# A change to a kernel

A Trainium2 kernel in raw Bass. Each change is traced through the code before it is run; then its result is given, and at the end why.

## The inputs

From the reference program:

~~~python
kernel_name = 'mk_xattn_seq_d2_seqx_r8_e5b3ff'
~~~

The reference program's inputs, by name, type and shape:

~~~text
x: float32 [8, 56, 256]
ctx_2048: float32 [8, 1500, 256]
mask_BxS2_bf1: bool [8, 1500]
L0_xattn_ln1_scale: float32 [256]
L0_xattn_ln1_offset: float32 [256]
L0_xattn_wq1: float32 [256, 2048]
L0_xattn_bq1: float32 [2048]
L0_xattn_wk1: float32 [256, 2048]
L0_xattn_bk1: float32 [2048]
L0_xattn_wv1: float32 [256, 2048]
L0_xattn_bv1: float32 [2048]
L0_xattn_wo1: float32 [2048, 256]
L0_xattn_bo1: float32 [256]
L0_xattn_bias_k1: float32 [1, 1, 16, 128]
L0_xattn_bias_v1: float32 [1, 1, 16, 128]
L0_xattn_ln2_scale: float32 [256]
L0_xattn_ln2_offset: float32 [256]
L0_xattn_wq2: float32 [256, 2048]
L0_xattn_bq2: float32 [2048]
L0_xattn_wk2: float32 [256, 2048]
L0_xattn_bk2: float32 [2048]
L0_xattn_wv2: float32 [256, 2048]
L0_xattn_bv2: float32 [2048]
L0_xattn_wo2: float32 [2048, 256]
L0_xattn_bo2: float32 [256]
L0_xattn_bias_k2: float32 [1, 1, 16, 128]
L0_xattn_bias_v2: float32 [1, 1, 16, 128]
L0_xattn_ln_mlp_scale: float32 [256]
L0_xattn_ln_mlp_offset: float32 [256]
L0_xattn_w_fc1: float32 [256, 1024]
L0_xattn_b_fc1: float32 [1024]
L0_xattn_w_fc2: float32 [1024, 256]
L0_xattn_b_fc2: float32 [256]
L1_xattn_Wq: float32 [256, 256]
L1_xattn_Wk: float32 [256, 256]
L1_xattn_Wv: float32 [256, 256]
L1_xattn_Wo: float32 [256, 256]
L1_xattn_ln_gamma: float32 [256]
L1_xattn_ln_beta: float32 [256]
L1_xattn_gate: float32 [1]
~~~

## The kernel

This version passes the check below. Parts that the changes do not touch are left out, as marked.

~~~python
from contextlib import ExitStack
import concourse.bass as bass
from concourse import mybir
ALU = mybir.AluOpType
ACT = mybir.ActivationFunctionType
F32 = mybir.dt.float32
F16 = mybir.dt.float16
BF16 = mybir.dt.bfloat16
U8 = mybir.dt.uint8
AX_X = mybir.AxisListType.X
B, Q, D, T, H, F = 8, 56, 256, 1500, 16, 1024
P = 128
DC = D // P
NQ = B * Q
R = H * Q
RT = R // P
TP = 125
# ... lines 18 to 22 left out
HPC = 4
WCH = H // HPC
L = 3
KD = 128
KA = D // H
HA = P // KA
AR = HA * Q
APAD = 4 * P
W_SCALE = 64.0
TOK_SCALE = 16.0
GROUP_A, GROUP_B = 4, 3
PIECES = 4
JP = NT // PIECES
EPS = 1e-5
QK_SCALE = KD ** -0.5 / W_SCALE ** 2
PROB_SCALE = 4096.0
# ... lines 39 to 51 left out
def build(nc, x_t, ctx_nat, ctx_t, mask, pack, vrows, a_scale, a_offset, gate, wq, wk, wv, wo, w1, w2, out):
    es = ExitStack()
    with es:
        def sb(name, shape, dt=F32):
            return es.enter_context(nc.sbuf_tensor(name, shape, dt))
        def sem(name):
            return es.enter_context(nc.semaphore(name))
        qc = sb("qc", [P, B, DC * R])
        qs16 = qc[:, :, :].bitcast(F16).rearrange("p b (s c r) -> p b s c r", s=2, c=DC)
        ctxT = sb("ctxT", [P, 2, 2, DC, T], F16)
        nat = sb("nat", [TP, 2, 2, NT, D], F16)
# ... lines 63 to 67 left out
        probT = arena[0:TP + 1, :].bitcast(F16).rearrange("p (s j r) -> p s j r", s=2, j=NT)
# ... lines 69 to 72 left out
        w16 = arena[:, at:2 * at].bitcast(F16).rearrange("p (k s n) -> p k s n", k=4, s=2)
        bvm = arena[0:H, 2 * at:2 * at + H * P].bitcast(F16).rearrange("p (s h k) -> p s h k", s=2, h=H)
        hT = arena[:, 2 * at:2 * at + DC * NQ].bitcast(F16).rearrange("p (s c n) -> p s c n", s=2, c=DC)
        hring = prob[:, :, :].rearrange("p i t -> p (i t)")[:, 0:4 * NQ].bitcast(F16)\
            .rearrange("p (k s n) -> p k s n", k=4, s=2)
        hid = prob[:, :, :].rearrange("p i t -> p (i t)")[:, 4 * NQ:6 * NQ].rearrange("p (k n) -> p k n", k=2)
        xc = prob[:, 0, 0:DC * NQ].rearrange("p (c n) -> p c n", c=DC)
        sq = prob[:, 1, 0:DC * NQ].rearrange("p (c n) -> p c n", c=DC)
        std = sb("std", [P, NQ])
# ... lines 82 to 84 left out
        bkd16 = sb("bkd16", [P, 2, 2, H], F16)
        bkm = sb("bkm", [P, 2, 2, H, H], F16)
        vr = sb("vr", [H, 2, 2, P])
        bvd = sb("bvd", [H, 2, P])
        bvd16 = vr[:, 0, :, :].rearrange("p i k -> p (i k)").bitcast(F16).rearrange("p (l s k) -> p l s k", l=2, s=2)
        small = sb("small", [P, 4 * NQ])
        tok16 = small[0:H, 0:NQ]
# ... lines 92 to 94 left out
        ptok = small[0:1, 2 * NQ:4 * NQ]
        ptok16 = small[0:H, NQ:2 * NQ]
        ptok_hl = tok16.bitcast(F16).rearrange("p (s n) -> p s n", s=2)
        ident = sb("ident", [P, P])
        dmean = sb("dmean", [P, P])
        selT = sb("selT", [P, 1], F16)
# ... lines 101 to 118 left out
        n0 = B * 2 * DC * APAD // 2
        qbd = flat[:, 0:n0].bitcast(F16).rearrange("p (b s c r) -> p b s c r", b=B, s=2, c=DC)
        keyT = flat[:, n0:n0 + 2 * DC * T].bitcast(F16).rearrange("p (i s c t) -> p i s c t", i=2, s=2, c=DC)
        aT = ctxT[:, 0, :, :, :]
        spare = ctxT[:, 1, :, :, :].rearrange("p s c t -> p (s c t)")
        wkv = spare[:, 0:4 * DC * D].rearrange("p (w s c e) -> p w s c e", w=2, s=2, c=DC)
# ... lines 125 to 132 stand in the diff
        TB = [es.enter_context(nc.psum_tensor(f"TB{i}", [P, 512], F32)) for i in range(2)]
        PV = [es.enter_context(nc.psum_tensor(f"PV{i}", [P, 512], F32)) for i in range(2)]
        M = es.enter_context(nc.psum_tensor("M", [P, 512], F32))
        QB = [S[0], S[1], PV[0], PV[1]]
# ... lines 137 to 150 left out
        xc_ready = sem("xc_ready")
        sq_ready = sem("sq_ready")
# ... lines 153 to 156 left out
        h_ready = sem("h_ready")
        x_ready = sem("x_ready")
# ... lines 159 to 168 left out
        m_mm = sem("m_mm")
        m_hi = sem("m_hi")
        m_lo = sem("m_lo")
        w_hi = sem("w_hi")
# ... lines 173 to 182 stand in the diff
        mask_term = sem("mask_term")
        score_ready = sem("score_ready")
        max_part = sem("max_part")
        negmax_ready = sem("negmax_ready")
# ... lines 187 to 229 left out
        chunks = []
        W_Q, W_O = [], []
        for l in range(2):
            W_Q.append(len(chunks))
            for n in range(2 * WCH):
                chunks.append(((wq, wk)[n % 2][l][n // 2], (qp_mm, DC * (H * l + HPC * (n // 2 + 1)))))
            W_O.append(len(chunks))
            for n in range(2 * WCH):
                chunks.append(((wv, wo)[n % 2][l][n // 2], (wo_mm, H * l + HPC * (n // 2 + 1))))
        W_KV = len(chunks)
        chunks += [(wk[2], None), (wv[2], None)]
        W_M = len(chunks)
        chunks += [((w1, w2)[n % 2][n // 2], ((f1_mm, f2_mm)[n % 2], 4 * (n // 2 + 1))) for n in range(4)]
        def split_of(i):
            n = i // 2
            w = chunks[n][0].shape[1] // 2
            part = slice(i % 2 * w, (i % 2 + 1) * w)
            if W_KV <= n < W_M:
                to = [wkv[:, n - W_KV, s, :, :].rearrange("p c e -> p (c e)")[:, part] for s in range(2)]
# ... lines 249 to 251 left out
        UB = [M, PV[1]]
        NFILL = PIECES * DC
        NKU = DC * NB
        NVU = NT // 2
        MU = NFILL + NKU + NVU
# ... lines 257 to 262 stand in the diff
                n, m = divmod(u - NFILL, DC)
                return keyT[:, par, half, m, n * CW:(n + 1) * CW], bank[:, 0:CW]
            c = 2 * (u - NFILL - NKU)
            return nat[:, par, half, c:c + 2, :].rearrange("p j d -> p (j d)"), bank[0:TP, :]
        def col(name, c):
            a = PACK[name] + c
            return pk[:, a:a + 1]
# ... lines 270 to 283 left out
        def group(l, grp):
            if l < 2:
                return (slice(0, GROUP_A * P) if grp == 0 else slice(GROUP_A * P, R)), DC * NT * 3
            return slice(grp * AR, (grp + 1) * AR), NT * 3
# ... lines 288 to 291 left out
        def _(sp):
            def weights(lo, hi):
                for n in range(lo, hi):
                    if n >= 4:
                        sp.wait_ge(w_lo, 2 * (n - 3))
                    src = chunks[n][0]
                    sp.dma_start(wring[:, n % 4, 0:src.shape[1]], src).then_inc(w_full[n % 4], 16)
            def piece(l, b, k, natural):
# ... lines 300 to 307 left out
                else:
# ... lines 309 to 311 left out
                    else:
                        sp.wait_ge(m_mm, MU * (b - 1) + SEQ.index(DC * k + DC - 1) + 1)
# ... lines 314 to 327 left out
            def token_row(l, b, par):
# ... lines 329 to 335 left out
                sp.dma_start(tokrow[0:1, par, :].rearrange("p (h q) -> p h q", h=H),
                             tok16[:, bass.ds(b * Q, Q)]).then_inc(tokrow_full[par], 16)
# ... lines 338 to 360 left out
            for l in range(L):
# ... lines 362 to 370 left out
                weights(W_O[l], W_O[l] + 4)
                for k in range(PIECES):
                    piece(l + 1, 0, k, l + 1 == 2)
                if l == 0:
                    weights(W_O[0] + 4, W_O[0] + 8)
                    for k in range(PIECES):
                        piece(1, 0, k, True)
                    weights(W_Q[1], W_Q[1] + 8)
                else:
# ... lines 380 to 383 left out
                    weights(W_O[1] + 4, len(chunks))
# ... lines 385 to 389 left out
        def _(pool):
# ... lines 391 to 411 left out
            def split(l, b, par, natural):
# ... lines 413 to 418 left out
                for k in range(PIECES):
# ... lines 420 to 431 left out
                    ins = nc.gpsimd.tensor_tensor(lo, src, hi, ALU.subtract)
                    ins.then_inc(stage_free, 1)
            link(nc.gpsimd.memset(hm[:, :], 1.0))
            link(nc.gpsimd.affine_select(out=hm[:, :], in_=hm[:, :], compare_op=ALU.is_ge, fill=0.0, base=0,
                                         pattern=[[-KA, HA]], channel_multiplier=1))
            link(nc.gpsimd.affine_select(out=hm[:, :], in_=hm[:, :], compare_op=ALU.is_ge, fill=0.0, base=KA - 1,
                                         pattern=[[KA, HA]], channel_multiplier=-1))
            nc.gpsimd.tensor_scalar(hms[:, :], hm[:, :], 1.0 / PROB_SCALE, None, ALU.mult).then_inc(const_ready, 1)
            def normalise(b):
# ... lines 441 to 444 left out
                for i, src in enumerate((mu, rstd)):
# ... lines 446 to 448 left out
                for k in range(PIECES):
                    pool.wait_ge(stage_full[k], 16 * slot_uses(2, b, True))
                    apart(pool)
                    for j in range(JP):
                        c = k * JP + j
                        ins = nc.gpsimd.tensor_scalar(stageN[:, k, j, :], stageN[:, k, j, :], mrb[:, 0, c:c + 1],
                                                      mrb[:, 1, c:c + 1], ALU.subtract, ALU.mult)
# ... lines 456 to 458 left out
                    nc.gpsimd.tensor_tensor(stageN[:, k, :, :], stageN[:, k, :, :], bc[0], ALU.mult)\
                        .then_inc(norm_step, 1)
                    pool.wait_ge(norm_step, base + 3 + 2 * k)
                    nc.gpsimd.tensor_tensor(stageN[:, k, :, :], stageN[:, k, :, :], bc[1], ALU.add)\
# ... lines 463 to 470 left out
            for l in range(L):
                first = 0
                if l == 0:
                    prepare(0, 0, 0)
                    prepare(0, 1, 1)
                    first = 2
                if l == 2:
                    prepare(2, 0, 0)
                    prepare(2, 1, 1)
                    first = 2
                with pool.Fori(first, B - 1, 2) as b:
# ... lines 482 to 492 left out
        def _(pe):
            def mm(o, a, c, start, stop, skip=False):
                return nc.tensor.matmul(o, a, c, start=start, stop=stop, skip_group_check=skip)
            def layer_norm(n, x_count):
                if n == 0:
                    pe.wait_ge(const_ready, 1)
                    pe.wait_ge(in_x, 16)
                else:
                    pe.wait_ge(x_ready, x_count)
                for c in range(DC):
                    ins = mm(S[2][:, 0:NQ], dmean[:, :], xT[:, c, :], c == 0, c == DC - 1)
                ins.then_inc(mean_ready, 1)
                pe.wait_ge(sq_ready, n + 1)
                for j in range(NQ // QP):
                    for c in range(DC):
                        ins = mm(S[0][0:QP, j:j + 1], sq[:, c, j * QP:(j + 1) * QP], dmean[:, 0:1], c == 0, c == DC - 1)
                ins.then_inc(var_ready, 1)
                pe.wait_ge(rs_ready, n + 1)
                for j in range(NQ // QP):
                    ins = mm(S[1][:, j * QP:(j + 1) * QP], std[0:QP, 4 + j:5 + j].broadcast_to([QP, P]),
                             ident[0:QP, 0:QP], True, True)
                ins.then_inc(rs_row, 1)
            PASSES = ((0, 0), (0, 1), (1, 0))
            def weights_in(n, half=1):
                pe.wait_ge(w_lo, 2 * n + half + 1)
                return w16[:, n % 4, :, :]
            def mm3(o, a, c, start, stop):
                for n, (i, j) in enumerate(PASSES):
# ... lines 521 to 533 stand in the diff
                def through_keys(h):
                    w = weights_in(W_Q[l] + h // HPC * 2 + 1).rearrange("p s (j n) -> p s j n", j=HPC)
                    pe.wait_ge(q_lo, H * l + h + 1)
                    q = lambda i: hring[:, h % 4, i, :]
# ... lines 538 to 554 left out
            def scores(l, b, s, par, first):
                g = B * l + b
                t = RT * g + s
                if first and s == 0:
# ... lines 559 to 565 stand in the diff
                    else:
                        pe.wait_ge(m_lo, MU * b + SEQ.index(NFILL + NKU - 1) + 1)
                bb = bass.ds(b, 1)
                for c in range(NB):
                    if l < 2 and not (first and s == 0):
                        pe.wait_ge(exp_done, 3 * t + c - 2)
                    if l == 2 and not (first and s == 0):
# ... lines 573 to 576 left out
                    for d in ds:
                        for qi, ci in ((0, 0), (0, 1), (1, 0)):
# ... lines 579 to 581 left out
                            else:
                                r0 = s * P - d * (R - APAD)
                                q = qbd[:, bb, qi, d, r0:r0 + P]
# ... lines 585 to 593 left out
            def turn(l, t, tpar, f, W):
# ... lines 595 to 599 left out
                bank = TB[(3 * tpar + f) % 2]
# ... lines 601 to 605 left out
            def average(l, b, par, grp, lo, hi):
# ... lines 607 to 609 left out
                if lo == 0:
                    pe.wait_ge(pt_lo, 3 * (RT * g + (GROUP_A if grp == 0 else RT)))
                    if grp == 0:
                        if l < 2:
                            pe.wait_ge(stage_free, 8 * g + 8)
                        else:
                            pe.wait_ge(m_lo, MU * b + MU)
# ... lines 617 to 639 left out
            def unit(b, par, at):
                if not (isinstance(b, int) and b == 0 and at < 2):
                    pe.wait_ge(m_lo, MU * b + at - 1)
                u, o = SEQ[at], UB[at % 2]
                if u < NFILL:
                    k, c = divmod(u, DC)
                    if c == 0:
                        pe.wait_ge(a_ready, 4 * b + k + 1)
                    for j in range(JP):
                        ins = nc.tensor.transpose(o[:, j * TP:(j + 1) * TP], stageN[:, k, j, c * P:(c + 1) * P],
                                                  ident[0:TP, 0:TP])
                elif u < NFILL + NKU:
                    n, m = divmod(u - NFILL, DC)
                    i = 0
                    for d in range(DC):
                        for wi, ai in ((0, 0), (0, 1), (1, 0)):
                            ins = mm(o[:, 0:CW], wkv[:, 0, wi, d, m * P:(m + 1) * P],
                                     aT[:, ai, d, n * CW:(n + 1) * CW], i == 0, i == 3 * DC - 1)
                            i += 1
                else:
                    for j in range(2):
                        c = 2 * (u - NFILL - NKU) + j
                        i = 0
                        for d in range(DC):
                            for wi, ai in ((0, 0), (1, 0), (0, 1)):
                                ins = mm(o[0:TP, j * D:(j + 1) * D], aT[:, ai, d, c * TP:(c + 1) * TP],
                                         wkv[:, 1, wi, d, :], i == 0, i == 3 * DC - 1)
                                i += 1
                ins.then_inc(m_mm, 1)
            def attention(l):
                W = TP + 1 if l < 2 else TP
                def body(b, par, first, last):
                    t0 = RT * (B * l + b)
                    for s in range(RT):
                        scores(l, b, s, par, first)
                        prev = s > 0 or not first
                        if prev:
# ... lines 677 to 683 stand in the diff
                        if work is not None:
                            grp, part, parts, back = work
                            n = group(l, grp)[1]
                            lo, hi = part * n // parts, (part + 1) * n // parts
                            mid = lo + (hi - lo) * 2 // 3
                        if work is None or (first and back):
# ... lines 690 to 696 left out
                        for u in units[2:3]:
                            unit(b + 1, 1 - par, u)
                    if last:
# ... lines 700 to 706 left out
            def output_projection(l):
                pe.wait_ge(avg_ready, 4 * B * (l + 1))
                def head(h):
# ... lines 710 to 713 left out
                    o = TB[h % 2][:, 0:NQ]
                    for c in range(DC):
                        w = weights_in(W_O[l] + h // HPC * 2, c).rearrange("p s (c n) -> p s c n", c=DC)
                        mm3(o, lambda i: w[:, i, c, j * KD:(j + 1) * KD], lambda i: qs16[:, :, i, c, h * Q:(h + 1) * Q],
# ... lines 718 to 722 left out
                def out(h):
                    w = weights_in(W_O[l] + h // HPC * 2 + 1).rearrange("p s (j n) -> p s j n", j=HPC)
# ... lines 725 to 730 left out
                head(1)
                for h in range(H):
                    if h + 2 < H:
# ... lines 734 to 740 stand in the diff
                    if f >= 2:
# ... lines 742 to 747 stand in the diff
                def out(f):
                    w = weights_in(W_M + f // 4 * 2 + 1).rearrange("p s (j n) -> p s j n", j=4)
                    pe.wait_ge(f1_lo, f + 1)
# ... lines 751 to 760 left out
            layer_norm(0, 0)
# ... lines 762 to 764 left out
            layer_norm(1, DC)
# ... lines 766 to 768 left out
            pe.wait_ge(w_lo, 2 * W_M)
            pe.wait_ge(x_ready, 2 * DC)
            for u in range(MU // 2):
                unit(0, 0, u)
            layer_norm(2, 2 * DC)
# ... lines 774 to 785 stand in the diff
                for c in range(DC):
                    ins = mm(PV[m][:, 0:NQ], wqo[:, 1, c, m * P:(m + 1) * P], attnT[:, c, :], c == 0, c == DC - 1)
                ins.then_inc(wo_mm, 1)
        @block.scalar
        def _(act):
# ... lines 791 to 796 stand in the diff
                act.wait_ge(var_ready, n + 1)
                nc.scalar.activation(std[0:QP, 0:4], S[0][0:QP, 0:4], ACT.Sqrt, bias=epsc[0:QP, :])\
                    .then_inc(std_ready, 1)
                for c in range(DC):
                    act.wait_ge(xn_ready, DC * n + c + 1)
                    nc.scalar.activation(hT[:, 0, c, :], xc[:, c, :], ACT.Identity,
                                         bias=col(f"ln_offset{n}", c)).then_inc(h_hi, 1)
            def weights_high(i):
                n = i // 2
                act.wait_ge(w_full[n % 4], 16 * (n // 4 + 1))
                if n >= 4 and not W_KV <= n < W_M and chunks[n - 4][1]:
                    act.wait_ge(*chunks[n - 4][1])
                raw, hi, _ = split_of(i)
                nc.scalar.activation(hi, raw, ACT.Copy, scale=W_SCALE).then_inc(w_hi, 1)
            def query_projection(l):
                for h in range(H + 1):
                    if h < H:
# ... lines 814 to 816 left out
                        nc.scalar.activation(hring[:, h % 4, 0, :], TB[h % 2][:, 0:NQ], ACT.Identity,
                                             bias=col(("bq", l), h)).then_inc(q_hi, 1)
                    if h + 4 < 4 * WCH:
                        weights_high(2 * W_Q[l] + h + 4)
                    if h > 0:
                        for c in range(DC):
                            n = DC * (H * l + h - 1) + c
                            act.wait_ge(qp_mm, n + 1)
                            o = qs16[:, :, 0, c, (h - 1) * Q:h * Q]
                            nc.scalar.activation(o, QB[n % 4][:, 0:NQ].rearrange("p (b q) -> p b q", b=B),
                                                 ACT.Copy, scale=QK_SCALE).then_inc(qp_hi, 1)
                table(ACT.Exp)
                act.wait_ge(tok_scores, l + 1)
                nc.scalar.activation(tok16, M[0:H, 0:NQ], ACT.Copy, scale=QK_SCALE).then_inc(tok16_ready, 1)
            def exponentiate(l, t, tp, c, first):
                i = tp % 2
                w = CW + 1 if l < 2 and c == NB - 1 else CW
                if c == 0:
                    act.wait_ge(negmax_ready, t + 1)
                    if l < 2 and not first:
# ... lines 837 to 839 left out
                nc.scalar.activation(o, src, ACT.Exp, bias=nmax[:, i, :],
                                     accum_out=sum3[:, i, c:c + 1]).then_inc(exp_done, 1)
            def high_half(l, g, t, tp, s, f, W, fresh):
# ... lines 843 to 848 left out
                src = TB[(3 * tp + f) % 2][0:W, :].rearrange("p (j r) -> p j r", j=TPB)
                nc.scalar.activation(o, src, ACT.Copy).then_inc(pt_hi, 1)
            def store_average(l, b, k):
# ... lines 852 to 854 left out
                r0, r1 = (0, GROUP_A * P) if grp == 0 else (GROUP_A * P, R)
                o = qs16[:, bass.ds(b, 1), 0, d, r0:r1].rearrange("p b r -> p (b r)")
                nc.scalar.activation(o, PV[k % 2][:, 0:r1 - r0], ACT.Copy, scale=1.0 / PROB_SCALE)\
                    .then_inc(avg_hi, 1)
            def move_average(b, grp):
# ... lines 860 to 863 left out
                nc.scalar.activation(picked, PV[0][:, 0:AR], ACT.Copy).then_inc(avg_moved, 1)
            def store_token(l, b, grp):
# ... lines 866 to 869 left out
                r0, r1 = (0, GROUP_A * P) if grp == 0 else (GROUP_A * P, R)
                nc.scalar.activation(ptok[:, r0:r1], M[0:1, 0:r1 - r0], ACT.Copy,
                                     scale=TOK_SCALE / PROB_SCALE).then_inc(ptok_evac, 1)
                if grp == 1:
                    act.wait_ge(ptok_evac, 2 * g + 2)
                    act.dma_start(ptok16[:, bass.ds(b * Q, Q)],
                                  ptok[0:1, :].rearrange("p (h q) -> p h q", h=H)).then_inc(ptok_moved, 16)
            def unit_high(b, par, at):
                u = SEQ[at]
                act.wait_ge(m_mm, MU * b + at + 1)
                if u < NFILL:
                    k, c = divmod(u, DC)
                    o, src, scale = aT[:, 0, c, k * JP * TP:(k + 1) * JP * TP], UB[at % 2][:, 0:JP * TP], 1.0
                else:
                    o, src = unit_out(par, at, 0)
                    scale = 1.0 / W_SCALE
                nc.scalar.activation(o, src, ACT.Copy, scale=scale).then_inc(m_hi, 1)
            def mask_row(b, par):
                act.wait_ge(mask_full, 16 * b + 16)
                nc.scalar.activation(maskb[:, par, :], mask8[:, :], ACT.Copy, accum_out=anym[:, 0:1])\
                    .then_inc(mask_sum, 1)
                act.wait_ge(mask_term, 4 * b + 4)
                nc.scalar.activation(maskb[:, par, :], mask8[:, :], ACT.Identity, scale=MASKED,
                                     bias=anym[:, 3:4]).then_inc(mask_ready, 1)
            def attention(l):
                W = TP + 1 if l < 2 else TP
                def body(b, par, first, last):
                    t0 = RT * (B * l + b)
                    for s in range(RT):
# ... lines 899 to 905 stand in the diff
                                high_half(l, B * l + b - (s == 0), t0 + s - 1, tp, ps, f, W, start or
                                          (l == 2 and first))
                            for u in units[f - 1:f] if f else []:
                                unit_high(b + 1, 1 - par, u)
                            exponentiate(l, t0 + s, RT * par + s, f, start and s < 2)
                        if prev:
                            high_half(l, B * l + b - (s == 0), t0 + s - 1, tp, ps, 2, W, start or
                                      (l == 2 and first))
                        if l == 2:
                            if s == 5 and not last:
                                mask_row(b + 1, 1 - par)
                            for u in units[2:3]:
                                unit_high(b + 1, 1 - par, u)
                            if s in (0, 3) and not first:
                                move_average(b - 1, s // 3)
                            continue
                        if s == 0 and not first:
# ... lines 923 to 925 left out
                        if s == 2 and not first:
                            store_average(l, b - 1, 2)
                        if s == 3 and not first and l < 2:
                            store_token(l, b - 1, 1)
                        if s == 4 and not first:
# ... lines 931 to 933 left out
                    if last:
# ... lines 935 to 948 left out
            def output_projection(l):
                for i in range(2):
                    weights_high(2 * W_O[l] + i)
                act.wait_ge(ptok_moved, 16 * B * (l + 1))
                nc.scalar.activation(ptok_hl[:, 0, :], ptok16, ACT.Copy).then_inc(ptok_hi, 1)
                for i in range(2, 4):
                    weights_high(2 * W_O[l] + i)
                for h in range(H):
                    act.wait_ge(ah_mm, H * l + h + 1)
                    if h >= 4:
# ... lines 959 to 966 stand in the diff
            layer_norm(0)
            act.wait_ge(bq_scaled, 1)
# ... lines 969 to 992 stand in the diff
                    act.wait_ge(f1_lo, f - 1)
                nc.scalar.activation(hid[:, f % 2, :], TB[f % 2][:, 0:NQ], ACT.Gelu, scale=1.0 / W_SCALE,
                                     bias=col("b_fc1", f)).then_inc(f1_act, 1)
# ... lines 996 to 1008 stand in the diff
            def layer_norm(n, meanwhile=()):
# ... lines 1010 to 1018 stand in the diff
                nc.vector.reciprocal(std[0:QP, 4:8], std[0:QP, 0:4]).then_inc(rs_ready, 1)
                dve.wait_ge(rs_row, n + 1)
                for c in range(DC):
                    nc.vector.scalar_tensor_tensor(xc[:, c, :], xc[:, c, :], col(f"ln_scale{n}", c), S[1][:, 0:NQ],
# ... lines 1023 to 1031 stand in the diff
                nc.vector.scalar_tensor_tensor(lo, raw, W_SCALE, hi, ALU.mult, ALU.subtract).then_inc(w_lo, 1)
            def head_low(h, ready, n, bias, done):
                dve.wait_ge(ready, n)
                nc.vector.scalar_tensor_tensor(hring[:, h % 4, 1, :], TB[h % 2][:, 0:NQ], bias, hring[:, h % 4, 0, :],
                                               ALU.add, ALU.subtract).then_inc(done, 1)
            def query_projection(l):
                for h in range(H + 1):
                    if h < H:
                        head_low(h, q_hi, H * l + h + 1, col(("bq", l), h), q_lo)
                    if h + 4 < 4 * WCH:
                        weights_low(2 * W_Q[l] + h + 4)
                    if h > 0:
                        for c in range(DC):
                            n = DC * (H * l + h - 1) + c
                            dve.wait_ge(qp_hi, n + 1)
                            hi, lo = (qs16[:, :, i, c, (h - 1) * Q:h * Q] for i in range(2))
                            nc.vector.scalar_tensor_tensor(
                                lo, QB[n % 4][:, 0:NQ].rearrange("p (b q) -> p b q", b=B), QK_SCALE, hi,
                                ALU.mult, ALU.subtract).then_inc(qp_lo, 1)
                for c in range(DC):
                    ins = nc.vector.tensor_scalar(xT[:, c, :], xT[:, c, :], col(f"bo{l}", c), None, ALU.add)
                ins.then_inc(x_biased, 1)
            def average_low(l, b, k):
# ... lines 1055 to 1057 left out
                r0, r1 = (0, GROUP_A * P) if grp == 0 else (GROUP_A * P, R)
                hi, lo = (qs16[:, bass.ds(b, 1), i, d, r0:r1].rearrange("p b r -> p (b r)") for i in range(2))
                nc.vector.scalar_tensor_tensor(lo, PV[k % 2][:, 0:r1 - r0], 1.0 / PROB_SCALE, hi,
                                               ALU.mult, ALU.subtract).then_inc(avg_ready, 1)
            def output_projection(l):
                for i in range(2):
                    weights_low(2 * W_O[l] + i)
                dve.wait_ge(ptok_hi, l + 1)
                nc.vector.tensor_tensor(ptok_hl[:, 1, :], ptok16, ptok_hl[:, 0, :], ALU.subtract).then_inc(ptok_lo, 1)
                for i in range(2, 4):
# ... lines 1068 to 1075 stand in the diff
                dve.wait_ge(score_ready, 3 * t + c + 1)
                if l < 2:
                    nc.vector.tensor_reduce(mx3[:, i, c:c + 1], S[c][:, 0:w], AX_X, ALU.max).then_inc(max_part, 1)
                else:
# ... lines 1080 to 1082 left out
                    nc.vector.tensor_tensor_reduce(
                        out=prob[:, i, c * CW:(c + 1) * CW], in0=S[c][:, 0:CW],
                        in1=maskb[:, par, c * CW:(c + 1) * CW], scale=1.0, scalar=-3.0e38,
                        op0=ALU.add, op1=ALU.max, accum_out=mx3[:, i, c:c + 1]).then_inc(max_part, 1)
# ... lines 1087 to 1091 left out
            def normalise(l, t, tp):
# ... lines 1093 to 1095 left out
                nc.vector.tensor_reduce(rsum[:, i, 0:1], sum3[:, i, 0:NB], AX_X, ALU.add).then_inc(sum_ready, 1)
# ... lines 1097 to 1099 left out
                nc.vector.tensor_scalar(prob[:, i, 0:w], prob[:, i, 0:w], rsum[:, i, 1:2], PROB_SCALE,
                                        ALU.mult, ALU.mult).then_inc(probs_ready, 1)
            def low_half(t, tp, s, f, W):
                dve.wait_ge(pt_hi, 3 * t + f + 1)
                hi, lo = (probT[0:W, i, f * TPB:(f + 1) * TPB, s * P:(s + 1) * P] for i in range(2))
                src = TB[(3 * tp + f) % 2][0:W, :].rearrange("p (j r) -> p j r", j=TPB)
                nc.vector.tensor_tensor(lo, src, hi, ALU.subtract).then_inc(pt_lo, 1)
            def unit_low(b, par, at):
                u = SEQ[at]
                dve.wait_ge(m_hi, MU * b + at + 1)
                if u < NFILL:
                    k, c = divmod(u, DC)
                    hi, lo = (aT[:, i, c, k * JP * TP:(k + 1) * JP * TP] for i in range(2))
                    nc.vector.tensor_tensor(lo, UB[at % 2][:, 0:JP * TP], hi, ALU.subtract).then_inc(m_lo, 1)
                else:
                    hi, src = unit_out(par, at, 0)
                    lo, _ = unit_out(par, at, 1)
                    nc.vector.scalar_tensor_tensor(lo, src, 1.0 / W_SCALE, hi, ALU.mult, ALU.subtract)\
                        .then_inc(m_lo, 1)
            def pick_average(b, grp):
                n = 2 * b + grp + 1
                heads = picked.rearrange("p (h q) -> p h q", h=HA)
                dve.wait_ge(avg_moved, n)
                nc.vector.tensor_tensor(heads, heads, hms[:, :].unsqueeze(2).broadcast_to([P, HA, Q]), ALU.mult)\
                    .then_inc(picked_ready, 1)
                dve.wait_ge(picked_ready, n)
                nc.vector.tensor_reduce(attnT[:, grp, bass.ds(b * Q, Q)], heads.rearrange("p h q -> p q h"),
                                        AX_X, ALU.add).then_inc(avg_ready, 1)
# ... lines 1128 to 1133 left out
            def mask_term_of(b):
                dve.wait_ge(mask_sum, b + 1)
                base = 4 * b
                nc.vector.tensor_scalar(anym[:, 1:2], anym[:, 0:1], 1.0, 1.0, ALU.min, ALU.subtract)\
                    .then_inc(mask_term, 1)
                dve.wait_ge(mask_term, base + 1)
                nc.vector.tensor_scalar(anym[:, 2:3], anym[:, 1:2], 3.0e38, 4.0, ALU.mult, ALU.mult)\
                    .then_inc(mask_term, 1)
                dve.wait_ge(mask_term, base + 2)
                nc.vector.tensor_scalar(anym[:, 1:2], anym[:, 2:3], 0.0, -MASKED, ALU.mult, ALU.add)\
# ... lines 1144 to 1146 left out
            def attention(l):
                W = TP + 1 if l < 2 else TP
                def body(b, par, first, last):
                    t0 = RT * (B * l + b)
# ... lines 1151 to 1157 stand in the diff
                            maxima(l, t0 + s, RT * par + s, c, par)
                        row_maximum(l, t0 + s, RT * par + s)
                        if prev:
                            low_half(t0 + s - 1, tp, (s - 1) % RT, 0, W)
                            low_half(t0 + s - 1, tp, (s - 1) % RT, 1, W)
                        for u in units[0:2]:
                            unit_low(b + 1, 1 - par, u)
# ... lines 1165 to 1167 left out
                        if l == 2 and not last and s == 5:
                            mask_term_of(b + 1)
                        for u in units[2:3]:
                            unit_low(b + 1, 1 - par, u)
                        if l == 2 and not first and s in (1, 4):
                            pick_average(b - 1, s // 4)
                        if l < 2 and s % 2 == 0 and not (first and s < 6):
                            average_low(l, b if s == 6 else b - 1, (s // 2 + 1) % 4)
                        if l == 1 and not last and 2 <= s < 6:
                            context_stats(b + 1, s - 2)
                    if last:
# ... lines 1179 to 1189 left out
            def add_output(l):
# ... lines 1191 to 1195 left out
                for c in range(DC):
# ... lines 1197 to 1199 left out
                    nc.vector.scalar_tensor_tensor(xT[:, c, :], PV[c][:, 0:NQ], sc, xT[:, c, :],
                                                   ALU.mult, ALU.add).then_inc(x_ready, 1)
            dve.wait_ge(in_pack, 32)
            for l in range(2):
                a, c = PACK["bias_k", l], PACK["bk", l]
                ins = nc.vector.tensor_tensor(bkd[:, l, :], pk[:, a:a + H], pk[:, c:c + H], ALU.subtract)
            nc.vector.tensor_tensor(bvd[:, :, :], vr[:, :, 0, :], vr[:, :, 1, :], ALU.subtract).then_inc(bd_step, 1)
            dve.wait_ge(bd_step, 1)
            nc.vector.tensor_scalar(bkd16[:, :, 0, :], bkd[:, :, :], W_SCALE, None, ALU.mult)
            nc.vector.tensor_scalar(bvd16[:, :, 0, :], bvd[:, :, :], W_SCALE / TOK_SCALE, None, ALU.mult)\
                .then_inc(bd_step, 1)
            dve.wait_ge(bd_step, 2)
            nc.vector.scalar_tensor_tensor(bkd16[:, :, 1, :], bkd[:, :, :], W_SCALE, bkd16[:, :, 0, :],
                                           ALU.mult, ALU.subtract).then_inc(bkd_ready, 1)
            nc.vector.scalar_tensor_tensor(bvd16[:, :, 1, :], bvd[:, :, :], W_SCALE / TOK_SCALE, bvd16[:, :, 0, :],
                                           ALU.mult, ALU.subtract).then_inc(bvd_ready, 1)
            layer_norm(0, range(2 * W_Q[0], 2 * W_Q[0] + 4))
            for l in range(2):
                for n in ("bq", "bv"):
                    v = pk[:, PACK[n, l]:PACK[n, l] + H]
                    ins = nc.vector.tensor_scalar(v, v, W_SCALE, None, ALU.mult)
            ins.then_inc(bq_scaled, 1)
            query_projection(0)
# ... lines 1223 to 1229 stand in the diff
            attention(1)
            def ln_link(ins, n):
                ins.then_inc(ln_step, 1)
# ... lines 1233 to 1235 left out
            ln_link(nc.vector.tensor_tensor(mu[:, :], st[:, :, 1], st[:, :, 4], ALU.add), 1)
            ln_link(nc.vector.tensor_tensor(stt[:, 1, :], st[:, :, 1], st[:, :, 4], ALU.subtract), 2)
            ln_link(nc.vector.tensor_tensor(stt[:, 0, :], st[:, :, 2], st[:, :, 5], ALU.add), 3)
            ln_link(nc.vector.scalar_tensor_tensor(stt[:, 1, :], stt[:, 1, :], D / 4.0, stt[:, 1, :],
                                                   ALU.mult, ALU.mult), 4)
            nc.vector.tensor_scalar(mu[:, :], mu[:, :], 0.5, None, ALU.mult)
            nc.vector.tensor_tensor(stt[:, 0, :], stt[:, 0, :], stt[:, 1, :], ALU.add).then_inc(ln_step2, 1)
            dve.wait_ge(ln_step2, 1)
            ln_link(nc.vector.tensor_scalar(stt[:, 0, :], stt[:, 0, :], 1.0 / D, None, ALU.mult), 5)
            dve.wait_ge(sd_ready, 1)
# ... lines 1246 to 1260 stand in the diff
            for f in range(FC):
                dve.wait_ge(f1_act, f + 1)
                if f >= 4:
# ... lines 1264 to 1266 left out
                nc.vector.tensor_tensor(hring[:, f % 4, 1, :], hid[:, f % 2, :], hring[:, f % 4, 0, :],
                                        ALU.subtract).then_inc(f1_lo, 1)
            mask_term_of(0)
            nc.vector.memset(qbd[:, :, :, 0, AR:APAD], 0.0)
            nc.vector.memset(qbd[:, :, :, 1, 0:APAD - AR], 0.0)
            dve.wait_ge(f2_mm, FC)
            dve.wait_ge(x_biased, 3)
# ... lines 1274 to 1290 stand in the diff
_L1 = "L1_xattn_"
def kernel(**inputs):
    import numpy as np
# ... lines 1294 to 1303 left out
    def by_model_rows(w):
        return w.reshape(DC, P, WCH, -1).transpose(2, 1, 0, 3).reshape(WCH, P, -1)
    def by_head_rows(w):
        return w.reshape(WCH, HPC, -1, D).transpose(0, 2, 1, 3).reshape(WCH, w.shape[0] // H, -1)
# ... lines 1308 to 1337 left out
    by_layer = {n: [args.pop(f"{n}{l}") for l in range(L)] for n in ("wq", "wk", "wv", "wo")}
# ... lines 1339 to 1341 left out
    return np.ascontiguousarray(got.transpose(2, 1, 0).reshape(B, Q, D))
~~~

## The check

Each version is built for the chip and then run in the instruction-level simulator with its race detector on. The run must end, and the outputs must be finite and agree with the reference within bounds. A version can fail by a data race, a semaphore race, a deadlock, NaN or inf, wrong values, a read of memory that it has not written, or a refusal by the build. The simulator fills memory that was never written with NaN and refuses most reads of bytes that still belong to an earlier tile. The race detector takes semaphore waits and drains, with what follows from them, as order. Queue order serves between TensorE's matmuls and transposes, except in the row-tile case below; on another engine it does not order a compute instruction's write after an earlier compute instruction's read, whatever the distance. It also counts as data races, when nothing orders them, two engines on one PSUM bank and 32-partition quadrant, reads included; two matmuls from different row tiles of one tiling mode into one bank and quadrant; and two Pool instructions in which different Q7 cores both read or both write the same 16 partitions, the cores being counted from each operand's start partition. A wait on an engine's compute instruction covers its earlier compute instructions. Most reads of SBUF or PSUM bytes last written under another tensor's name are refused, padding included.

## Change 1, to the kernel above

~~~diff
--- before.py
+++ after.py
@@ -125,8 +125,7 @@
         wqo = spare[:, 4 * DC * D:8 * DC * D].bitcast(F32).rearrange("p (w c e) -> p w c e", w=2, c=DC)
         attnT = small[:, 0:DC * NQ].rearrange("p (c n) -> p c n", c=DC)
         picked = small[:, DC * NQ:DC * NQ + AR]
-        qf = small[:, 3 * NQ:4 * NQ]
-        qhl = std[:, :].bitcast(F16).rearrange("p (s n) -> p s n", s=2)
+        qhl = small[:, 2 * NQ:4 * NQ].bitcast(F16).rearrange("p (m s n) -> p m s n", m=2, s=2)
         hm = sb("hm", [P, HA])
         hms = sb("hms", [P, HA])
         S = [es.enter_context(nc.psum_tensor(f"S{i}", [P, 512], F32)) for i in range(NB)]
@@ -173,10 +172,8 @@
         w_lo = sem("w_lo")
         in_qo = sem("in_qo")
         aq_mm = sem("aq_mm")
-        aq_f = sem("aq_f")
         aq_hi = sem("aq_hi")
         aq_lo = sem("aq_lo")
-        qbd_half = sem("qbd_half")
         qbd_ready = sem("qbd_ready")
         picked_ready = sem("picked_ready")
         mask_sum = sem("mask_sum")
@@ -257,6 +254,10 @@
         UNITS = [[0, 1], [2, 3, 4], [8, 9, 5], [6, 10, 7], [11, 12, 14], [13, 15, 16], [17, 18, 19]]
         SEQ = [u for units in UNITS for u in units]
         UNITS_AT = [[SEQ.index(u) for u in units] for units in UNITS]
+        EARLY_STEPS = 3
+        EARLY = sum(len(units) for units in UNITS[:EARLY_STEPS])
+        def units_at(l, s, first, last):
+            return [] if l < 2 or last or (first and s < EARLY_STEPS) else UNITS_AT[s]
         def unit_out(par, at, half):
             u, bank = SEQ[at], UB[at % 2]
             if u < NFILL + NKU:
@@ -521,13 +522,14 @@
                     ins = mm(o, a(i), c(j), start and n == 0, stop and n == 2)
                 return ins
             def query_projection(l):
-                pe.wait_ge(h_ready, l + 1)
                 def query(h):
                     if l > 0 or h >= 2:
                         pe.wait_ge(q_lo, H * l + h - 1)
                     j = h % HPC
                     for c in range(DC):
                         w = weights_in(W_Q[l] + h // HPC * 2, c).rearrange("p s (c n) -> p s c n", c=DC)
+                        if h == 0:
+                            pe.wait_ge(h_ready, DC * l + c + 1)
                         ins = mm3(TB[h % 2][:, 0:NQ], lambda i: w[:, i, c, j * KD:(j + 1) * KD],
                                   lambda i: hT[:, i, c, :], c == 0, c == DC - 1)
                     ins.then_inc(q_mm, 1)
@@ -559,7 +561,7 @@
                     if l < 2:
                         pe.wait_ge(qp_lo, DC * H * (l + 1))
                     else:
-                        pe.wait_ge(qbd_ready, 1)
+                        pe.wait_ge(qbd_ready, 2 * DC)
                 if s == 0:
                     if l < 2:
                         pe.wait_ge(stage_free, 8 * g + 4)
@@ -677,7 +679,7 @@
                             tp = RT * par + s - 1 if s > 0 else RT * (1 - par) + RT - 1
                             turn(l, t0 + s - 1, tp, 0, W)
                             turn(l, t0 + s - 1, tp, 1, W)
-                        units = UNITS_AT[s] if l == 2 and not last else []
+                        units = units_at(l, s, first, last)
                         for u in units[0:2]:
                             unit(b + 1, 1 - par, u)
                         work = pv_part(l, s)
@@ -734,7 +736,6 @@
                         head(h + 2)
                     out(h)
             def mlp():
-                pe.wait_ge(h_ready, 3)
                 pe.wait_ge(m_lo, MU)
                 def hidden(f):
                     w = weights_in(W_M + f // 4 * 2).rearrange("p s (c n) -> p s c n", c=DC)
@@ -742,6 +743,8 @@
                         pe.wait_ge(f1_act, f - 1)
                     j = f % 4
                     for c in range(DC):
+                        if f == 0:
+                            pe.wait_ge(h_ready, 2 * DC + c + 1)
                         ins = mm3(TB[f % 2][:, 0:NQ], lambda i: w[:, i, c, j * P:(j + 1) * P],
                                   lambda i: hT[:, i, c, :], c == 0, c == DC - 1)
                     ins.then_inc(f1_mm, 1)
@@ -774,12 +777,16 @@
             for u in range(MU // 2, MU):
                 unit(0, 0, u)
             mlp()
+            for u in range(2):
+                unit(1, 1, u)
             pe.wait_ge(x_ready, 3 * DC)
             pe.wait_ge(in_qo, 32)
             for m in range(DC):
                 for c in range(DC):
                     ins = mm(TB[m][:, 0:NQ], wqo[:, 0, c, m * P:(m + 1) * P], xT[:, c, :], c == 0, c == DC - 1)
                 ins.then_inc(aq_mm, 1)
+            for u in range(2, EARLY):
+                unit(1, 1, u)
             attention(2)
             pe.wait_ge(avg_ready, 8 * B + 2 * B)
             for m in range(DC):
@@ -791,6 +798,10 @@
             def table(f):
                 nc.scalar.activation(warm[:, :], epsc[:, :], f)
             def layer_norm(n):
+                for c in range(DC):
+                    act.wait_ge(xc_ready, DC * n + c + 1)
+                    ins = nc.scalar.activation(sq[:, c, :], xc[:, c, :], ACT.Square)
+                ins.then_inc(sq_ready, 1)
                 if n == 0:
                     act.wait_ge(const_ready, 1)
                 table(ACT.Sqrt)
@@ -899,7 +910,7 @@
                         prev = s > 0 or not first
                         tp = RT * par + s - 1 if s > 0 else RT * (1 - par) + RT - 1
                         ps = (s - 1) % RT
-                        units = UNITS_AT[s] if l == 2 and not last else []
+                        units = units_at(l, s, first, last)
                         start = first and l == 0
                         for f in range(NB):
                             if prev and f < 2:
@@ -959,8 +970,7 @@
                         act.wait_ge(wo_mm, H * l + h - 3)
                     nc.scalar.activation(hring[:, h % 4, 0, :], TB[h % 2][:, 0:NQ], ACT.Identity,
                                          bias=col(("bv", l), h)).then_inc(ah_hi, 1)
-                    if h + 4 < 4 * WCH:
-                        weights_high(2 * W_O[l] + h + 4)
+                    weights_high(2 * W_O[l] + h + 4)
             act.wait_ge(in_pack, 32)
             for i in range(4):
                 weights_high(2 * W_Q[0] + i)
@@ -969,24 +979,20 @@
             query_projection(0)
             attention(0)
             output_projection(0)
-            for i in range(4):
-                weights_high(2 * W_Q[1] + i)
             layer_norm(1)
             query_projection(1)
             attention(1)
             act.wait_ge(ln_step, 5)
             nc.scalar.activation(rstd[:, :], stt[:, 0, :], ACT.Sqrt, bias=epsc[0:TP, :]).then_inc(sd_ready, 1)
             output_projection(1)
-            for i in range(2 * W_KV, 2 * W_M):
-                weights_high(i)
             for u in range(MU // 2):
                 unit_high(0, 0, u)
             layer_norm(2)
-            for u in range(MU // 2, MU):
+            table(ACT.Gelu)
+            for n, u in enumerate(range(MU // 2, MU)):
                 unit_high(0, 0, u)
-            table(ACT.Gelu)
-            for i in range(2 * W_M, 2 * len(chunks)):
-                weights_high(i)
+                if n < 2 * (len(chunks) - W_M):
+                    weights_high(2 * W_M + n)
             for f in range(FC):
                 act.wait_ge(f1_mm, f + 1)
                 if f >= 2:
@@ -996,13 +1002,23 @@
             mask_row(0, 0)
             act.wait_ge(in_aud, 48)
             nc.scalar.activation(tg[:, 1:2], tg[:, 0:1], ACT.Tanh).then_inc(tg_ready, 1)
+            table(ACT.Exp)
+            for u in range(2):
+                unit_high(1, 1, u)
             for m in range(DC):
                 act.wait_ge(aq_mm, m + 1)
-                if m > 0:
-                    act.wait_ge(qbd_half, 1)
-                nc.scalar.activation(qf, TB[m][:, 0:NQ], ACT.Copy, scale=KA ** -0.5).then_inc(aq_f, 1)
-                act.wait_ge(aq_f, m + 1)
-                nc.scalar.activation(qhl[:, 0, :], qf, ACT.Copy).then_inc(aq_hi, 1)
+                nc.scalar.activation(qhl[:, m, 0, :], TB[m][:, 0:NQ], ACT.Copy, scale=KA ** -0.5).then_inc(aq_hi, 1)
+            early = list(range(2, EARLY))
+            for m in range(DC):
+                act.wait_ge(aq_hi, m + 1)
+                for j in range(HA):
+                    r0 = j * Q + m * (APAD - AR)
+                    ins = nc.scalar.activation(qbd[:, :, 0, m, r0:r0 + Q],
+                                               qhl[:, m, 0, :].rearrange("p (b q) -> p b q", b=B), ACT.Copy,
+                                               scale=hm[:, j:j + 1])
+                    if j % 2 and early:
+                        unit_high(1, 1, early.pop(0))
+                ins.then_inc(qbd_ready, 1)
             attention(2)
         @block.vector
         def _(dve):
@@ -1010,9 +1026,7 @@
                 dve.wait_ge(mean_ready, n + 1)
                 for c in range(DC):
                     ins = nc.vector.tensor_tensor(xc[:, c, :], xT[:, c, :], S[2][:, 0:NQ], ALU.subtract)
-                ins.then_inc(xc_ready, 1)
-                dve.wait_ge(xc_ready, n + 1)
-                nc.vector.tensor_tensor(sq, xc, xc, ALU.mult).then_inc(sq_ready, 1)
+                    ins.then_inc(xc_ready, 1)
                 for i in meanwhile:
                     weights_low(i)
                 dve.wait_ge(std_ready, n + 1)
@@ -1023,9 +1037,8 @@
                                                    ALU.mult, ALU.mult).then_inc(xn_ready, 1)
                 for c in range(DC):
                     dve.wait_ge(h_hi, DC * n + c + 1)
-                    ins = nc.vector.scalar_tensor_tensor(hT[:, 1, c, :], xc[:, c, :], col(f"ln_offset{n}", c),
-                                                         hT[:, 0, c, :], ALU.add, ALU.subtract)
-                ins.then_inc(h_ready, 1)
+                    nc.vector.scalar_tensor_tensor(hT[:, 1, c, :], xc[:, c, :], col(f"ln_offset{n}", c),
+                                                   hT[:, 0, c, :], ALU.add, ALU.subtract).then_inc(h_ready, 1)
             def weights_low(i):
                 dve.wait_ge(w_hi, i + 1)
                 raw, hi, lo = split_of(i)
@@ -1068,8 +1081,7 @@
                     weights_low(2 * W_O[l] + i)
                 for h in range(H):
                     head_low(h, ah_hi, H * l + h + 1, col(("bv", l), h), ah_lo)
-                    if h + 4 < 4 * WCH:
-                        weights_low(2 * W_O[l] + h + 4)
+                    weights_low(2 * W_O[l] + h + 4)
             def maxima(l, t, tp, c, par):
                 i = tp % 2
                 w = CW + 1 if l < 2 and c == NB - 1 else CW
@@ -1151,7 +1163,7 @@
                     for s in range(RT):
                         prev = s > 0 or not first
                         tp = RT * par + s - 1 if s > 0 else RT * (1 - par) + RT - 1
-                        units = UNITS_AT[s] if l == 2 and not last else []
+                        units = units_at(l, s, first, last)
                         if l == 2 and s == 0:
                             dve.wait_ge(mask_ready, b + 1)
                         for c in range(NB):
@@ -1223,7 +1235,7 @@
             attention(0)
             output_projection(0)
             add_output(0)
-            layer_norm(1, range(2 * W_Q[1], 2 * W_Q[1] + 4))
+            layer_norm(1)
             query_projection(1)
             for k in range(PIECES):
                 context_stats(0, k)
@@ -1246,15 +1258,13 @@
             nc.vector.reciprocal(rstd[:, :], rstd[:, :]).then_inc(rstd_ready, 1)
             output_projection(1)
             add_output(1)
-            for i in range(2 * W_KV, 2 * W_M):
-                weights_low(i)
             for u in range(MU // 2):
                 unit_low(0, 0, u)
             layer_norm(2)
-            for u in range(MU // 2, MU):
+            for n, u in enumerate(range(MU // 2, MU)):
                 unit_low(0, 0, u)
-            for i in range(2 * W_M, 2 * len(chunks)):
-                weights_low(i)
+                if n < 2 * (len(chunks) - W_M):
+                    weights_low(2 * W_M + n)
             for c in range(DC):
                 ins = nc.vector.tensor_scalar(xT[:, c, :], xT[:, c, :], col("b_fc2", c), None, ALU.add)
             ins.then_inc(x_biased, 1)
@@ -1274,17 +1284,23 @@
             for c in range(DC):
                 nc.vector.scalar_tensor_tensor(xT[:, c, :], PV[c][:, 0:NQ], 1.0 / W_SCALE, xT[:, c, :],
                                                ALU.mult, ALU.add).then_inc(x_ready, 1)
+            for u in range(2):
+                unit_low(1, 1, u)
             for m in range(DC):
                 dve.wait_ge(aq_hi, m + 1)
-                nc.vector.tensor_tensor(qhl[:, 1, :], qf, qhl[:, 0, :], ALU.subtract).then_inc(aq_lo, 1)
+                nc.vector.scalar_tensor_tensor(qhl[:, m, 1, :], TB[m][:, 0:NQ], KA ** -0.5, qhl[:, m, 0, :],
+                                               ALU.mult, ALU.subtract).then_inc(aq_lo, 1)
+            early = list(range(2, EARLY))
+            for m in range(DC):
                 dve.wait_ge(aq_lo, m + 1)
-                for i in range(2):
-                    for j in range(HA):
-                        r0 = j * Q + m * (APAD - AR)
-                        ins = nc.vector.tensor_scalar(qbd[:, :, i, m, r0:r0 + Q],
-                                                      qhl[:, i, :].rearrange("p (b q) -> p b q", b=B),
-                                                      hm[:, j:j + 1], None, ALU.mult)
-                ins.then_inc((qbd_half, qbd_ready)[m], 1)
+                for j in range(HA):
+                    r0 = j * Q + m * (APAD - AR)
+                    ins = nc.vector.tensor_scalar(qbd[:, :, 1, m, r0:r0 + Q],
+                                                  qhl[:, m, 1, :].rearrange("p (b q) -> p b q", b=B),
+                                                  hm[:, j:j + 1], None, ALU.mult)
+                    if j % 2 and early:
+                        unit_low(1, 1, early.pop(0))
+                ins.then_inc(qbd_ready, 1)
             attention(2)
             add_output(2)
 _L0 = "L0_xattn_"
~~~

### Trace

1. The diff, in order.
- Aliases: `qf` goes. `qhl` moves from `std` to `small[:, 2 * NQ:4 * NQ]`, with an m axis.
- Semaphores `aq_f` and `qbd_half` go.
- `EARLY_STEPS = 3`, `EARLY` and `units_at` are added.
- PE `query_projection` and `mlp`: `h_ready` is waited per c.
- PE `scores`: `qbd_ready` is waited at `2 * DC`.
- PE main: `unit(1, 1, 0..1)` goes between `mlp()` and the `x_ready` wait, and `unit(1, 1, 2..EARLY-1)` goes after the aq matmuls. Banks are `UB` = M, PV[1].
- ACT: it takes over `sq`. `weights_high` runs past the layer's own chunks. W_M splits interleave with units. The high half of `qbd` moves to ACT, and early units are added.
- DVE: `xc_ready` and `h_ready` are incremented per c. Weight and unit loops match ACT's. `qhl` low comes straight from TB. The low half of `qbd` stays and early units are added.

2. Space and aliasing of `qhl`. NQ = 448. The slice has 896 floats, or 1792 F16, which is 2 x 2 x 448 and fits. HA = 128/16 = 8 and AR = 448, so `picked` is `small[:, 896:1344]`, the same bytes as `qhl[:, 0]`. Does `move_average` overwrite it too soon? Its write is in `attention(2)` at `not first`, after batch 0's scores. PE passed `pe.wait_ge(qbd_ready, 2 * DC)` before those scores. ACT's wait inside `move_average` is among the omitted lines, but the averages it copies are PE products that follow that wait. The name stays `small`, so bytes are not read under another tensor's name.

3. Count of `qbd_ready`. ACT adds 1 per m and DVE adds 1 per m, four in all. The wait is for 4, the whole total, so no subset meets it. `ins` in both loops stays the last qbd write, since the unit calls do not assign it. Closed.

4. `xc_ready` and `sq`. DVE increments per c, so norm n ends at 2n + 2. ACT waits `DC * n + c + 1`, that is 1 and 2 for n = 0 and 5 and 6 for n = 2. `sq_ready` comes after both squares, and PE waits for n + 1. DVE's later in-place write of `xc` needs ACT's reads of `xc` finished: `sq_ready` leads to `var_ready`, `std_ready`, `rs_ready` and `rs_row`, and `dve.wait_ge(rs_row, n + 1)` closes it.

5. `h_ready`. It is now DC per norm. PE waits `DC * l + c + 1` at h = 0, which gives 1, 2, 3, 4, and the MLP waits 5, 6. Later heads follow on PE. These counts agree.

6. Weight stream in `output_projection`. h = 0..15 gives `2 * W_O[l] + 4` to `+ 19`. Eight chunks use 16 splits, so the extra four are the first two chunks of `W_Q[1]` for l = 0 or W_KV for l = 1. This equals the removed loops, so ACT and DVE keep the same order. At h = 12, l = 0, ACT waits for the user of `chunks[n - 4]`, W_O chunk 4, at wo_mm 12. PE's `out(11)` needs heads up to 13. Head 13's weights are splits 12 and 13, made at h = 8 and 9, and its bank needs only head 11's low half. No cycle appears. The W_KV writes to `spare` go into `ctxT[:, 1]` after `attention(1)`; output projection heads wait `avg_ready` at `4 * B * (l + 1)`, after the layer's averages, and ACT follows `ah_mm`. Closed.

7. W_M splits. n runs over 10 units and `2 * (len(chunks) - W_M)` = 8, so all eight are made on ACT and DVE in the same order. `mlp` waits `m_lo` at MU, which is unaffected.

8. The early units. NFILL = 8, NKU = 6, NVU = 6 and MU = 20. EARLY = 2 + 3 + 3 = 8. `units_at` skips s = 0, 1, 2 when first, on all three engines. The m_lo counts for batch 1 run 21..28 early, then on. DVE and ACT each do 0, 1, then six at j = 1, 3, 5, 7 of m = 0 and j = 1, 3 of m = 1. All six are popped.

9. Bank of the first two early units. `UB = [M, PV[1]]` makes at = 1 write PV[1]. PE issues `mlp()`, then
`for u in range(2): unit(1, 1, u)`
then `pe.wait_ge(x_ready, 3 * DC)`.
The MLP result sits in PV[0] and PV[1]: DVE does `dve.wait_ge(f2_mm, FC)` and then reads `PV[c][:, 0:NQ]` for c = 0, 1, raising `x_ready` to 5 and 6. Is the transpose into PV[1] held until the c = 1 read?

10. Test of that question with numbers. In `unit(1, 1, 0)` the wait is `m_lo >= 20 + 0 - 1 = 19`. SEQ[0] = 0 gives k = 0, c = 0, so it also waits `a_ready >= 5`. In `unit(1, 1, 1)` the wait is `m_lo >= 20 + 1 - 1 = 20`. SEQ[1] = 1 gives c = 1, so there is no `a_ready` wait. The increments to `m_lo` 19 and 20 are DVE's `unit_low(0, 0, 18)` and `unit_low(0, 0, 19)`, issued before DVE's MLP loop and long before the PV[1] read. `mlp` itself already waited for `m_lo` MU = 20, so these waits add nothing. `m_lo` 21, which would follow the read, is asked for only at at = 2, and that unit stands after the `x_ready` wait.

11. Could `a_ready >= 5` carry the order? It counts Pool's normalised pieces, and 5 is the first piece of batch 1. The printed Pool lines wait on `stage_full` and `norm_step`; the SP load behind them waits `m_mm` for batch 0's fills. None follows `x_ready` 6. Some Pool lines (in 441-470) and the definition of `apart` are left out, but no printed line gives Pool a dependency on the MLP sum.

12. So PE transposes four 125-column blocks (JP = 12/4 = 3 blocks, correcting the count: 375 columns) into PV[1] partitions 0-127 while DVE may still be before or in its read of PV[1] columns 0-447. The Trainium skill's PSUM page says two engines on one bank and quadrant at once is a hardware error, to be guarded against with a semaphore. Here there is none, and the transpose may also destroy the MLP sum before it is added.

13. Remaining places. TB[m] for aq is written after `x_ready` 6 and read by ACT, then by DVE after `aq_hi`; later turns come after `qbd_ready` 4. Both aq operands are legal, with PSUM as one tensor input on DVE. The early units 2..7 follow m_lo 21..26, which DVE and ACT supply in their loops. ACT's `qhl` reads wait `aq_hi` m + 1. These hold.

14. Weighing. The one fault found is the unordered write of PV[1] by `unit(1, 1, 1)` against DVE's MLP read of PV[1]. Wrong values could follow from it, but the missing order exists on every schedule and the race detector meets it at that access. The forecast is a data race on PSUM bank PV[1].

Verdict before the run: it fails with a data race (chance of passing: 5 in 100).

### Result

The version failed with a data race.

~~~text
PsumBankConflict: PSUM bank conflict (core 0): DVE READ(PV1) and the earlier PE WRITE(PV1) both use PSUM bank 6, partitions 0-31, and nothing orders them: the earlier instruction is PE instruction #7076 and engine DVE is only synchronized with PE instructions through #7070.
Prior Instruction I-7624 :  PE Matmult out=[dt.float32@PV1_set+250:[[512, 128], [1, 125]]] in=[dt.float32@ident_set:[[128, 125], [1, 125]], dt.float32@stage_set+640:[[3072, 125], [1, 128]]] start_tensor_calc=True stop_tensor_calc=True is_transpose=True tile_size=(128, 128) tile_position=(0, 0)  update:S[m_mm]++1
Current Instruction I-15077 : DVE TensorScalarPtr out=[dt.float32@xT_set+448:[[896, 128], [1, 448]]] in=[dt.float32@PV1_set:[[512, 128], [1, 448]], 0.015625, dt.float32@xT_set+448:[[896, 128], [1, 448]]] op0=AluOpType.mult reverse0=False op1=AluOpType.add reverse1=False apply_transpose=False is_tensor_scalar_addr=False is_scalar_tensor_tensor=True is_tensor_tensor_scan=False negate_second_output=False  update:S[x_ready]++1
~~~

## Trying a fix

Steps 9 to 12 found this. PE #7076, a transpose into `PV1_set+250`, is block j = 2 of `unit(1, 1, 1)`. The DVE read of PV1 raises `x_ready`, and DVE knows PE only through #7070. The repair must put `x_ready` 6 before that unit.

~~~diff
--- before.py
+++ after.py
@@ -778,7 +778,7 @@
                 unit(0, 0, u)
             mlp()
-            for u in range(2):
-                unit(1, 1, u)
+            unit(1, 1, 0)
             pe.wait_ge(x_ready, 3 * DC)
+            unit(1, 1, 1)
             pe.wait_ge(in_qo, 32)
             for m in range(DC):
~~~

`x_ready` 6 comes from the DVE read of PV[1], so the transpose now follows both reads of the MLP sum. Unit 0 writes only M and stays early. DVE raises `x_ready` before its first `unit_low(1, 1, u)`, so the wait closes no cycle, and no count changes. The remaining risk is a second fault in the early units or the ACT-written half of `qbd`, which the stopped run never reached; the printed waits cover both. Chance of passing: 87 in 100.

The patched version passed the check.

The run confirms that placing `unit(1, 1, 1)` behind `x_ready` 6 removes the conflict and shows no second fault under the checker; the patched version was not run on a chip. The patch cures the fault. It gives up only the possible overlap of unit 1 with the end of the MLP sum and its evacuation; unit 0 stays early. Unit 1 could also stand after the aq matmuls. "never reached" holds for the ACT-written `qbd` half, but the PE transposes of units 0 and 1 had been reached. "the printed waits cover both" says too much for the early fills: they wait for `a_ready`, and the Pool lines that raise it are left out.

## Why change 1 failed

The deciding rule, in the Trainium skill's PSUM page, is that two engines may not use one bank and quadrant unordered. Before the change, PE issued every unit of batch 1 inside `attention(2)`, after `pe.wait_ge(x_ready, 3 * DC)`. By that page a chip is exposed to a PSUM_COLLISION error and wrong reads, and an early transpose would overwrite columns 0-374 of the MLP sum.

The trace in hindsight. The forecast of the trace was right. Step 10 decided it: the wait of unit 1 is already met before the MLP sum is read. Step 9 had named the pair of accesses, and both steps hold.

Step 12 first says "four 125-column blocks" but corrects this in the same sentence to 3, and 375 columns is right.

Step 11 leaned on left-out Pool lines for `a_ready`, and step 2 on left-out wait lines of `move_average`. The message settles the first, since it finds no order between the two accesses. The pass of the patched version shows nothing wrong with the second under the checker.

To carry over. When work that writes PSUM is moved ahead of a wait, check for each moved unit which bank it lands in and whether a wait that still comes before it puts it after the other engines' last use of that bank and quadrant.
